# Expert phase: per-expert staging of the first-layer bias for the Gelu activations on the Scalar engine

A Trainium2 kernel in raw Bass, reviewed for correctness before it was run.

## The reference

~~~python
import numpy as np
import jax
import jax.numpy as jnp
def _softmax(x, axis=-1):
    return jax.nn.softmax(x, axis=axis)
def _gelu(x):
    return jax.nn.gelu(x, approximate=True)
def _silu(x):
    return jax.nn.silu(x)
def _sigmoid(x):
    return jax.nn.sigmoid(x)
def _layernorm(x, axis=-1, eps=1e-05):
    m = jnp.mean(x, axis=axis, keepdims=True)
    v = jnp.var(x, axis=axis, keepdims=True)
    return (x - m) / jnp.sqrt(v + eps)
def _scatter_add(tgt, idx, src, axis=0):
    return tgt.at[idx].add(src)
def _segment_sum(src, seg, n):
    return jax.ops.segment_sum(src, seg, n)
kernel_name = 'mk_xattn_ffn_d1_seqx_r8_37946d'
def setup_inputs(seed: int=0):
    np.random.seed(seed)
    _w = jnp.asarray
    def _rec_inputs():
        import jax
        import jax.numpy as jnp
        _rk = jax.random.key(seed)
        x = 7.22e-05 + 1 * jax.random.normal(jax.random.fold_in(_rk, 1), (32, 64, 128), jnp.float32)
        _lenS = 64 - jax.random.randint(jax.random.fold_in(_rk, 7), (32,), 0, max(1, 64 // 4) + 1, jnp.int32)
        _lenS2 = 64 - jax.random.randint(jax.random.fold_in(_rk, 8), (32,), 0, max(1, 64 // 4) + 1, jnp.int32)
        _ctx_1024P = jax.random.normal(jax.random.fold_in(_rk, 11), (32, 16, 128), jnp.float32)
        _ctx_1024c = jax.random.dirichlet(jax.random.fold_in(_rk, 511), 0.3 * jnp.ones((16,), jnp.float32), (32, 64))
        _ctx_1024t = jnp.einsum('bsk,bkd->bsd', _ctx_1024c, _ctx_1024P)
        _ctx_1024t = _ctx_1024t * jax.lax.rsqrt(jnp.mean(jnp.square(_ctx_1024t)) + 1e-12) * 0.953939
        ctx_1024 = 4.13588e-05 + 0.999923 * (_ctx_1024t + 0.3 * jax.random.normal(jax.random.fold_in(_rk, 611), (32, 64, 128), jnp.float32))
        return (x, ctx_1024)
    x, ctx_1024 = _rec_inputs()
    def _L0_xattn_setup():
        import jax, jax.numpy as jnp
        import numpy as np
        import math
        EMBED_DIM = 128
        NUM_HEADS = 16
        HEAD_DIM = EMBED_DIM // NUM_HEADS
        key = jax.random.key(seed)
        ks = jax.random.split(key, 11)
        B, S, D = (4, 256, EMBED_DIM)
        scale = 1.0 / math.sqrt(D)
        inp = {'q': jax.random.normal(ks[0], (B, S, D), dtype=jnp.float32), 'k': jax.random.normal(ks[1], (B, S, D), dtype=jnp.float32), 'v': jax.random.normal(ks[2], (B, S, D), dtype=jnp.float32), 'Wq': jax.random.normal(ks[3], (D, D), dtype=jnp.float32) * scale, 'bq': jnp.zeros((D,), dtype=jnp.float32), 'Wk': jax.random.normal(ks[4], (D, D), dtype=jnp.float32) * scale, 'bk': jnp.zeros((D,), dtype=jnp.float32), 'Wv': jax.random.normal(ks[5], (D, D), dtype=jnp.float32) * scale, 'bv': jnp.zeros((D,), dtype=jnp.float32), 'Wo': jax.random.normal(ks[6], (D, D), dtype=jnp.float32) * scale, 'bo': jnp.zeros((D,), dtype=jnp.float32)}
        return inp
    _L0_xattn_all = _L0_xattn_setup()
    _L0_xattn_in = {k: v for k, v in _L0_xattn_all.items() if k in ('Wq', 'bq', 'Wk', 'bk', 'Wv', 'bv', 'Wo', 'bo')}
    del _L0_xattn_all
    def _L0_ffn_setup():
        import jax, jax.numpy as jnp
        import numpy as np
        B, S, H = (8, 128, 128)
        FF = 512
        E = 8
        TOP_K = 2
        LN_EPS = 1e-12
        def _layernorm(x, w, b):
            mu = jnp.mean(x, axis=-1, keepdims=True)
            var = jnp.mean(jnp.square(x - mu), axis=-1, keepdims=True)
            return (x - mu) * jax.lax.rsqrt(var + LN_EPS) * w + b
        key = jax.random.key(seed)
        ks = jax.random.split(key, 8)
        sc_h = 1.0 / np.sqrt(H)
        sc_ff = 1.0 / np.sqrt(FF)
        return {'hidden_states': jax.random.normal(ks[0], (B, S, H), jnp.float32), 'router_w': jax.random.normal(ks[1], (E, H), jnp.float32) * sc_h, 'router_b': jnp.zeros((E,), jnp.float32), 'w1': jax.random.normal(ks[2], (E, FF, H), jnp.float32) * sc_h, 'b1': jax.random.normal(ks[3], (E, FF), jnp.float32) * 0.01, 'w2': jax.random.normal(ks[4], (E, H, FF), jnp.float32) * sc_ff, 'b2': jax.random.normal(ks[5], (E, H), jnp.float32) * 0.01, 'ln_w': jnp.ones((H,), jnp.float32), 'ln_b': jnp.zeros((H,), jnp.float32)}
    _L0_ffn_all = _L0_ffn_setup()
    _L0_ffn_in = {k: v for k, v in _L0_ffn_all.items() if k in ('router_w', 'router_b', 'w1', 'b1', 'w2', 'b2', 'ln_w', 'ln_b')}
    del _L0_ffn_all
    return {'x': x, 'ctx_1024': ctx_1024, 'L0_xattn_Wq': _L0_xattn_in['Wq'], 'L0_xattn_bq': _L0_xattn_in['bq'], 'L0_xattn_Wk': _L0_xattn_in['Wk'], 'L0_xattn_bk': _L0_xattn_in['bk'], 'L0_xattn_Wv': _L0_xattn_in['Wv'], 'L0_xattn_bv': _L0_xattn_in['bv'], 'L0_xattn_Wo': _L0_xattn_in['Wo'], 'L0_xattn_bo': _L0_xattn_in['bo'], 'L0_ffn_router_w': _L0_ffn_in['router_w'], 'L0_ffn_router_b': _L0_ffn_in['router_b'], 'L0_ffn_w1': _L0_ffn_in['w1'], 'L0_ffn_b1': _L0_ffn_in['b1'], 'L0_ffn_w2': _L0_ffn_in['w2'], 'L0_ffn_b2': _L0_ffn_in['b2'], 'L0_ffn_ln_w': _L0_ffn_in['ln_w'], 'L0_ffn_ln_b': _L0_ffn_in['ln_b']}
def reference(x, ctx_1024, L0_xattn_Wq, L0_xattn_bq, L0_xattn_Wk, L0_xattn_bk, L0_xattn_Wv, L0_xattn_bv, L0_xattn_Wo, L0_xattn_bo, L0_ffn_router_w, L0_ffn_router_b, L0_ffn_w1, L0_ffn_b1, L0_ffn_w2, L0_ffn_b2, L0_ffn_ln_w, L0_ffn_ln_b):
    import jax
    import jax.numpy as jnp
    def _L0_xattn_ref(q, k, v, Wq, bq, Wk, bk, Wv, bv, Wo, bo):
        import jax, jax.numpy as jnp
        import numpy as np
        import math
        EMBED_DIM = 128
        NUM_HEADS = 16
        HEAD_DIM = EMBED_DIM // NUM_HEADS
        B, S, D = q.shape
        H, Hd = (NUM_HEADS, HEAD_DIM)
        qh = (q @ Wq.T + bq).reshape(B, S, H, Hd).transpose(0, 2, 1, 3)
        kh = (k @ Wk.T + bk).reshape(B, S, H, Hd).transpose(0, 2, 1, 3)
        vh = (v @ Wv.T + bv).reshape(B, S, H, Hd).transpose(0, 2, 1, 3)
        scores = jnp.einsum('bhqd,bhkd->bhqk', qh, kh) / math.sqrt(Hd)
        probs = jax.nn.softmax(scores, axis=-1)
        attn = jnp.einsum('bhqk,bhkd->bhqd', probs, vh)
        concat = attn.transpose(0, 2, 1, 3).reshape(B, S, D)
        return concat @ Wo.T + bo
    def _L0_ffn_ref(hidden_states, router_w, router_b, w1, b1, w2, b2, ln_w, ln_b):
        import jax, jax.numpy as jnp
        import numpy as np
        B, S, H = (8, 128, 128)
        FF = 512
        E = 8
        TOP_K = 2
        LN_EPS = 1e-12
        def _layernorm(x, w, b):
            mu = jnp.mean(x, axis=-1, keepdims=True)
            var = jnp.mean(jnp.square(x - mu), axis=-1, keepdims=True)
            return (x - mu) * jax.lax.rsqrt(var + LN_EPS) * w + b
        b, s, h = hidden_states.shape
        flat = hidden_states.reshape(-1, h)
        logits = flat @ router_w.T + router_b
        topk_vals, topk_idx = jax.lax.top_k(logits, TOP_K)
        topk_w = jax.nn.softmax(topk_vals, axis=-1)
        out = jnp.zeros_like(flat)
        n_exp = w1.shape[0]
        for e in range(n_exp):
            cw = jnp.sum(jnp.where(topk_idx == e, topk_w, 0.0), axis=-1)
            y = jax.nn.gelu(flat @ w1[e].T + b1[e], approximate=False)
            y = y @ w2[e].T + b2[e]
            out = out + y * cw[:, None]
        out = out.reshape(b, s, h) + hidden_states
        return _layernorm(out, ln_w, ln_b)
    x = x + _L0_xattn_ref(_layernorm(x, axis=-1), ctx_1024, ctx_1024, L0_xattn_Wq, L0_xattn_bq, L0_xattn_Wk, L0_xattn_bk, L0_xattn_Wv, L0_xattn_bv, L0_xattn_Wo, L0_xattn_bo)
    x = x + _L0_ffn_ref(_layernorm(x, axis=-1), L0_ffn_router_w, L0_ffn_router_b, L0_ffn_w1, L0_ffn_b1, L0_ffn_w2, L0_ffn_b2, L0_ffn_ln_w, L0_ffn_ln_b)
    return x
_drawn_inputs = setup_inputs
def setup_inputs(seed=0):
    import zlib
    import numpy as np
    out = dict(_drawn_inputs(seed))
    spreads = {'L0_xattn_bq': (0.0, 0.1),
     'L0_xattn_bk': (0.0, 2.0),
     'L0_xattn_bv': (0.0, 0.1),
     'L0_xattn_bo': (0.0, 0.1),
     'L0_ffn_router_b': (0.0, 0.1),
     'L0_ffn_ln_w': (1.0, 0.2),
     'L0_ffn_ln_b': (0.0, 0.1)}
    factors = {'L0_ffn_b1': 25.265, 'L0_ffn_b2': 8.0}
    for name, (base, spread) in spreads.items():
        noise = np.random.default_rng([zlib.crc32(name.encode()), seed]).standard_normal(out[name].shape)
        drawn = base * np.exp(spread * noise) if base else spread * noise
        out[name] = jnp.asarray(drawn.astype(out[name].dtype))
    for name, factor in factors.items():
        out[name] = (out[name] * factor).astype(out[name].dtype)
    return out
~~~

## The kernel before

This version passed the check below.

~~~python
from contextlib import ExitStack
import concourse.bass as bass
from concourse import mybir
ALU = mybir.AluOpType
ACT = mybir.ActivationFunctionType
AX = mybir.AxisListType
F32 = mybir.dt.float32
F16 = mybir.dt.float16
BF16 = mybir.dt.bfloat16
P = 128
D = 128
HEADS = 16
HD = D // HEADS
BATCH, SEQ = 32, 64
TOKENS = BATCH * SEQ
PAIRS = TOKENS // P
SLOTS = 3
STAGES = 4
EXPERTS = 8
FF = 512
FC = FF // P
BLOCKS = TOKENS // 512
BT = 512 // P
EPS_OUT = 1e-12
WARM = 10
CHUNK = 4
SCALE = float(HD) ** -0.5
EPS_IN = 1e-5
def attention(nc, x1, w_hi, w_lo, x, ctxT, w4, consts, bo, w_ffn):
    with ExitStack() as stack:
        def sb(name, shape, dt=F32):
            return stack.enter_context(nc.sbuf_tensor(name, shape, dt))
        def pb(name, shape, dt=F32):
            return stack.enter_context(nc.psum_tensor(name, shape, dt))
        def sem(name):
            return stack.enter_context(nc.semaphore(name))
        x_sb = sb("x_sb", [P, PAIRS, D])
        x_res = sb("x_res", [P, PAIRS, D])
        w_raw = sb("w_raw", [P, 2 * EXPERTS, 512])
        ctx_sb = [sb(f"ctx{i}", [P, P]) for i in range(SLOTS)]
        w = sb("w", [P, 4, D])
        cst = sb("cst", [P, P + 11])
        id32, mh, mm, b_col = cst[:, 0:P], cst[:, P:P + 4], cst[:, P + 4:P + 8], cst[:, P + 8:P + 11]
        bq_s = sb("bq_s", [P, 1])
        bo_row = sb("bo_row", [P, D])
        bv_mat = sb("bv_mat", [P, P])
        bvo = sb("bvo", [P, D])
        id16 = sb("id16", [P, P], F16)
        sel = sb("sel", [P, 4, 4, 96], F16)
        stats = sb("stats", [P, PAIRS, 6])
        mv = sb("mv", [P, PAIRS, 2])
        half = sb("half", [P, PAIRS])
        veps = sb("veps", [P, PAIRS])
        rstd = sb("rstd", [P, PAIRS])
        nmr = sb("nmr", [P, PAIRS])
        nmean = sb("nmean", [P, PAIRS])
        xh = [sb(f"xh{i}", [P, D]) for i in range(SLOTS)]
        xr = [sb(f"xr{i}", [P, D]) for i in range(SLOTS)]
        cols = [sb(f"cols{i}", [P, 2, P]) for i in range(SLOTS)]
        qk = [sb(f"qk{i}", [P, 2, P]) for i in range(SLOTS)]
        qk_hi = [sb(f"qk_hi{i}", [P, 2, P], F16) for i in range(SLOTS)]
        qk_lo = [sb(f"qk_lo{i}", [P, 2, P], F16) for i in range(SLOTS)]
        kbd = [sb(f"kbd{i}", [P, 4, P], F16) for i in range(SLOTS)]
        q_stack = [sb(f"q_stack{i}", [P, 4, P], F16) for i in range(SLOTS)]
        k_stack = [sb(f"k_stack{i}", [P, 4, P], F16) for i in range(SLOTS)]
        qbd = [sb(f"qbd{i}", [P, 4, 4, P], F16) for i in range(SLOTS)]
        vbd = [sb(f"vbd{i}", [P, 2, 8, 17]) for i in range(SLOTS)]
        nmax = [sb(f"nmax{i}", [P, 4, 32], F16) for i in range(SLOTS)]
        pT = [sb(f"pT{i}", [P, 4, 256]) for i in range(SLOTS)]
        rden = [sb(f"rden{i}", [P, 8, 2]) for i in range(SLOTS)]
        att = [sb(f"att{i}", [P, 8, 2, HD]) for i in range(SLOTS)]
        psS = pb("psS", [P, 2, 512])
        psT = pb("psT", [P, 2, 512])
        psR = [pb("psRq", [P, 4, P]), pb("psRk", [P, 4, P])]
        psA = pb("psA", [P, 512])
        psV = pb("psV", [P, 512])
        act_warm = sb("act_warm", [P, 1])
        warm = sb("warm", [P, 512], BF16)
        warm_ready = sem("warm_ready")
        x_in = [sem(f"x_in{c}") for c in range(PAIRS // CHUNK)]
        wraw_in = [sem(f"wraw_in{i}") for i in range(4)]
        hi_split = sem("hi_split")
        lo_split = sem("lo_split")
        ctx_in = sem("ctx_in")
        w_in = sem("w_in")
        c_in = sem("c_in")
        const_ready = sem("const_ready")
        pool_const = sem("pool_const")
        stats_raw = sem("stats_raw")
        stats_ready = sem("stats_ready")
        rs = sem("rs")
        bvo_ps = sem("bvo_ps")
        bvo_sb = sem("bvo_sb")
        res_ready = sem("res_ready")
        xh_ready = sem("xh_ready")
        xr_ready = sem("xr_ready")
        colsT = sem("colsT")
        cols_sb = sem("cols_sb")
        qkv_ps = sem("qkv_ps")
        qkv_sb = sem("qkv_sb")
        bd_ready = sem("bd_ready")
        s_ps = sem("s_ps")
        max_ready = sem("max_ready")
        mT_ps = sem("mT_ps")
        rep_ps = sem("rep_ps")
        rep_sb = sem("rep_sb")
        mT_sb = sem("mT_sb")
        qbd_ready = sem("qbd_ready")
        hi_ready = sem("hi_ready")
        t_ps = sem("t_ps")
        exp_ready = sem("exp_ready")
        pv_ps = sem("pv_ps")
        rden_ready = sem("rden_ready")
        att_ready = sem("att_ready")
        out_done = sem("out_done")
        x_t = x.rearrange("(t p) d -> p t d", p=P)
        block = stack.enter_context(nc.Block())
        def steps(engine, step):
            for v in range(STAGES):
                step(v, v)
            with engine.Fori(0, (PAIRS - STAGES) // SLOTS) as i:
                for k in range(SLOTS):
                    step(i * SLOTS + (STAGES + k), STAGES + k, True)
            for v in range(PAIRS, PAIRS + STAGES):
                step(v, v)
        def runs(v0, lag, steady):
            return steady or 0 <= v0 - lag < PAIRS
        @block.sync
        def _(sp):
            sp.dma_start(x_sb[:, 0:CHUNK, :], x_t[:, 0:CHUNK, :]).then_inc(x_in[0], 16)
            sp.dma_start(w[:], w4).then_inc(w_in, 16)
            sp.dma_start(ctx_sb[0][:], ctxT[:, 0:P]).then_inc(ctx_in, 16)
            for c in range(1, PAIRS // CHUNK):
                sp.dma_start(x_sb[:, c * CHUNK:(c + 1) * CHUNK, :],
                             x_t[:, c * CHUNK:(c + 1) * CHUNK, :]).then_inc(x_in[c], 16)
            for v in range(1, PAIRS):
                sp.wait_ge(ctx_in, 16 * v)
                if v >= SLOTS:
                    sp.wait_ge(qkv_ps, v - SLOTS + 1)
                sp.dma_start(ctx_sb[v % SLOTS][:], ctxT[:, v * P:(v + 1) * P]).then_inc(ctx_in, 16)
                if v == 2:
                    for i in range(4):
                        sp.dma_start(w_raw[:, 4 * i:4 * i + 4, :], w_ffn[:, 4 * i:4 * i + 4, :]).then_inc(wraw_in[i], 16)
        @block.gpsimd
        def _(pool):
            g = nc.gpsimd
            g.memset(half[:], -0.5).then_inc(pool_const, 1)
            for i in range(SLOTS):
                g.memset(vbd[i][:], 0.0).then_inc(pool_const, 1)
                g.memset(nmax[i][:], 0.0).then_inc(pool_const, 1)
            pool.wait_ge(pool_const, 1 + 2 * SLOTS)
            for i in range(SLOTS):
                g.memset(k_stack[i][96:P], 1.0).then_inc(pool_const, 1)
            pool.wait_ge(pool_const, 1 + 3 * SLOTS)
            for i in range(SLOTS):
                for b in range(2):
                    g.memset(vbd[i][64 * b:64 * b + 64, b, :, 16:17], 1.0).then_inc(pool_const, 1)
            pool.wait_ge(pool_const, 1 + 5 * SLOTS)
            def rstd_of(c):
                t = slice(c * CHUNK, (c + 1) * CHUNK)
                pool.wait_ge(stats_ready, (c + 1) * CHUNK)
                g.tensor_scalar(veps[:, t], mv[:, t, 1], EPS_IN, 1.0, ALU.add, ALU.mult).then_inc(rs, 1)
                g.tensor_scalar(nmean[:, t], mv[:, t, 0], -1.0, 1.0, ALU.mult, ALU.mult).then_inc(rs, 1)
                pool.wait_ge(rs, 4 * c + 2)
                g.tensor_tensor(rstd[:, t], veps[:, t], half[:, t], ALU.pow).then_inc(rs, 1)
                pool.wait_ge(rs, 4 * c + 3)
                g.tensor_tensor(nmr[:, t], nmean[:, t], rstd[:, t], ALU.mult).then_inc(rs, 1)
                pool.wait_ge(rs, 4 * c + 4)
            def normalise(v, s, reused):
                at = bass.ds(v, 1)
                g.tensor_tensor(xr[s][:], x_sb[:, at, :].rearrange("p a d -> p (a d)"),
                                rstd[:, at].to_broadcast([P, D]), ALU.mult).then_inc(xr_ready, 1)
                if reused:
                    pool.wait_ge(colsT, v - (SLOTS - 1))
                    pool.nop()
                pool.wait_ge(xr_ready, v + 1)
                pool.nop()
                g.tensor_tensor(xh[s][:], xr[s][:], nmr[:, at].to_broadcast([P, D]), ALU.add).then_inc(xh_ready, 1)
            def residual(v):
                at = bass.ds(v, 1)
                g.tensor_tensor(x_res[:, at, :].rearrange("p a d -> p (a d)"),
                                x_sb[:, at, :].rearrange("p a d -> p (a d)"), bvo[:], ALU.add).then_inc(res_ready, 1)
            def low_part(v):
                at = bass.ds(v, 1)
                pool.wait_ge(hi_split, v + 1)
                pool.nop()
                g.tensor_tensor(w_lo[:, at, :].rearrange("p a d -> p (a d)"),
                                w_raw[:, at, :].rearrange("p a d -> p (a d)"),
                                w_hi[:, at, :].rearrange("p a d -> p (a d)"), ALU.subtract).then_inc(lo_split, 1)
            rstd_of(0)
            for v in range(SLOTS):
                normalise(v, v, False)
            for c in range(1, PAIRS // CHUNK):
                rstd_of(c)
            normalise(SLOTS, 0, True)
            pool.wait_ge(bvo_sb, 1)
            with pool.Fori(0, (PAIRS - STAGES) // SLOTS) as i:
                for k in range(SLOTS):
                    residual(i * SLOTS + k)
                    normalise(i * SLOTS + (STAGES + k), (STAGES + k) % SLOTS, True)
                    low_part(i * SLOTS + k)
            for v in range(PAIRS - STAGES, PAIRS):
                residual(v)
                low_part(v)
        @block.vector
        def _(dve):
            v_ = nc.vector
            v_.memset(warm[:], 0.0).then_inc(warm_ready, 1)
            def chunk_stats(c):
                dve.wait_ge(x_in[c], 16)
                for t in range(c * CHUNK, (c + 1) * CHUNK):
                    v_.bn_stats(stats[:, t, :], x_sb[:, t, :]).then_inc(stats_raw, 1)
                for t in range(c * CHUNK, (c + 1) * CHUNK):
                    dve.wait_ge(stats_raw, t + 1)
                    v_.bn_aggr(mv[:, t, :], stats[:, t, :]).then_inc(stats_ready, 1)
            chunk_stats(0)
            dve.wait_ge(c_in, 32)
            v_.tensor_copy(id16[:], id32).then_inc(const_ready, 1)
            v_.memset(sel[:], 0.0).then_inc(const_ready, 1)
            v_.memset(bv_mat[:], 1.0).then_inc(const_ready, 1)
            v_.tensor_scalar(bq_s[:], b_col[:, 0:1], SCALE, None, ALU.mult).then_inc(const_ready, 1)
            dve.wait_ge(const_ready, 4)
            for i, blocks in enumerate(((0, 2), (1,), (0, 1), (2,))):
                for k in blocks:
                    v_.tensor_copy(sel[:, i, :, 32 * k:32 * k + 32],
                                   id16[:].rearrange("p (g c) -> p g c", g=4)).then_inc(const_ready, 1)
            v_.tensor_scalar(bv_mat[:], bv_mat[:], b_col[:, 2:3], None, ALU.mult).then_inc(const_ready, 1)
            dve.wait_ge(bvo_ps, 1)
            v_.tensor_tensor(bvo[:], psV[:, 0:D], bo_row[:], ALU.add).then_inc(bvo_sb, 1)
            for c in range(1, PAIRS // CHUNK):
                chunk_stats(c)
            def step(v, v0, steady=False):
                s = v0 % SLOTS
                s1, s2, s3 = (v0 - 1) % SLOTS, (v0 - 2) % SLOTS, (v0 - 3) % SLOTS
                def largest(h):
                    dve.wait_ge(s_ps, 2 * v - 1 + h)
                    v_.tensor_reduce(nmax[s1][:, 2 * h:2 * h + 2, 0:4],
                                     psS[:, :, 0:256].rearrange("p g (h k) -> p g h k", h=4),
                                     AX.X, ALU.max, negate=True).then_inc(max_ready, 1)
                if runs(v0, 1, steady):
                    largest(0)
                if runs(v0, 2, steady):
                    dve.wait_ge(mT_sb, v - 1)
                    for j in range(4):
                        last = v_.tensor_scalar(qbd[s2][:, :, j, :], q_stack[s2][:], mm[:, j:j + 1], None, ALU.mult)
                    last.then_inc(qbd_ready, 1)
                if runs(v0, 3, steady) or runs(v0, 4, steady):
                    dve.wait_ge(pv_ps, v - 2)
                if runs(v0, 3, steady):
                    pv = psV[:, P:P + 272].rearrange("p (h b c) -> p h b c", h=8, b=2)
                    v_.reciprocal(rden[s3][:], pv[:, :, :, 16]).then_inc(rden_ready, 1)
                if runs(v0, 4, steady):
                    dve.wait_ge(res_ready, v - 3)
                    t = bass.ds(v - 4, 1)
                    v_.tensor_tensor(x1[:, t, :].rearrange("p a d -> p (a d)"), psV[:, 0:D],
                                     x_res[:, t, :].rearrange("p a d -> p (a d)"), ALU.add).then_inc(out_done, 1)
                if runs(v0, 3, steady):
                    dve.wait_ge(rden_ready, v - 2)
                    for h2 in range(2):
                        r = slice(64 * h2, 64 * h2 + 64)
                        for b in range(2):
                            last = v_.tensor_tensor(att[s3][64 * b:64 * b + 64, :, h2, :],
                                                    pv[r, :, b, 8 * h2:8 * h2 + 8],
                                                    rden[s3][r, :, b:b + 1].to_broadcast([64, 8, 8]), ALU.mult)
                    last.then_inc(att_ready, 1)
                if runs(v0, 0, steady):
                    dve.wait_ge(qkv_sb, v + 1)
                    v_.tensor_copy(qk_hi[s][:], qk[s][:]).then_inc(hi_ready, 1)
                    dve.wait_ge(hi_ready, v + 1)
                    v_.tensor_tensor(qk_lo[s][:], qk[s][:], qk_hi[s][:], ALU.subtract)
                    for j in range(4):
                        last = v_.tensor_scalar(kbd[s][:, j, :], qk_hi[s][:, 1, :], mh[:, j:j + 1], None, ALU.mult)
                    last.then_inc(bd_ready, 1)
                if runs(v0, 1, steady):
                    largest(1)
            dve.wait_ge(pool_const, 1 + 5 * SLOTS)
            steps(dve, step)
        @block.scalar
        def _(act):
            a = nc.scalar
            a.dma_start(cst[:], consts).then_inc(c_in, 16)
            a.dma_start(bo_row[:], bo.to_broadcast([P, D])).then_inc(c_in, 16)
            act.wait_ge(pool_const, 1)
            a.activation(act_warm[:], half[:, 0:1], ACT.Exp)
            act.wait_ge(c_in, 32)
            act.wait_ge(const_ready, 11)
            act.wait_ge(pool_const, 1 + 5 * SLOTS)
            for i in range(4):
                act.wait_ge(wraw_in[i], 16)
            def step(v, v0, steady=False):
                s, s1, s2 = v0 % SLOTS, (v0 - 1) % SLOTS, (v0 - 2) % SLOTS
                first, last = runs(v0, 0, steady), runs(v0, 4, steady)
                if first or last:
                    act.wait_ge(colsT, v + 1)
                    c0, c1 = (0 if first else 1), (2 if last else 1)
                    a.copy(cols[s][:, c0:c1, :], psA[:, c0 * P:c1 * P]).then_inc(cols_sb, 1)
                if runs(v0, 2, steady):
                    act.wait_ge(mT_ps, v - 1)
                    a.copy(q_stack[s2][96:P], psR[0][96:P].rearrange("p g q -> p (g q)")[:, 0:256].bitcast(F16)
                           .rearrange("p (g q) -> p g q", g=4)).then_inc(mT_sb, 1)
                if runs(v0, 1, steady):
                    act.wait_ge(rep_ps, v)
                    a.copy(q_stack[s1][0:96], psR[0][0:96])
                    a.copy(k_stack[s1][0:96], psR[1][0:96]).then_inc(rep_sb, 1)
                if first:
                    act.wait_ge(qkv_ps, v + 1)
                    a.activation(qk[s][:, 1, :], psA[:, P:2 * P], ACT.Identity, bias=b_col[:, 1:2])
                    a.activation(qk[s][:, 0, :], psA[:, 0:P], ACT.Identity, bias=bq_s[:, 0:1], scale=SCALE)
                    for b in range(2):
                        r = slice(64 * b, 64 * b + 64)
                        ins = a.copy(vbd[s][r, b, :, 0:16],
                                     psA[r, 2 * P:3 * P].rearrange("p (h c) -> p h c", h=8))
                    ins.then_inc(qkv_sb, 1)
                if runs(v0, 2, steady):
                    act.wait_ge(t_ps, v - 1)
                    a.activation(pT[s2][:].rearrange("p g q -> p (g q)"), psT[:].rearrange("p a q -> p (a q)"),
                                 ACT.Exp).then_inc(exp_ready, 1)
                if runs(v0, 3, steady):
                    at = bass.ds(v - 3, 1)
                    a.copy(w_hi[:, at, :].rearrange("p a d -> p (a d)"),
                           w_raw[:, at, :].rearrange("p a d -> p (a d)")).then_inc(hi_split, 1)
            steps(act, step)
        @block.tensor
        def _(pe):
            t_ = nc.tensor
            pe.wait_ge(warm_ready, 1)
            for _ in range(WARM):
                t_.matmul(psS[:, 0, :], warm[:, 0:P], warm[:], start=True, stop=True)
            pe.wait_ge(w_in, 16)
            pe.wait_ge(const_ready, 11)
            t_.matmul(psV[:, 0:D], bv_mat[:], w[:, 3, :], start=True, stop=True).then_inc(bvo_ps, 1)
            def scores(v, v0, h):
                s1 = (v0 - 1) % SLOTS
                if h == 0:
                    pe.wait_ge(bd_ready, v)
                if v0 > 1 or h:
                    pe.wait_ge(max_ready, 2 * v - 2 + h)
                for gl in range(2):
                    g0 = 32 * (2 * h + gl)
                    for b in range(2):
                        c = slice(64 * b, 64 * b + 64)
                        last = t_.matmul(psS[c, gl, 0:256], qk_hi[s1][g0:g0 + 32, 0, c],
                                         kbd[s1][g0:g0 + 32, :, c], start=True, stop=True)
                last.then_inc(s_ps, 1)
            def step(v, v0, steady=False):
                s, s1, s2, s3, s4 = (v0 % SLOTS, (v0 - 1) % SLOTS, (v0 - 2) % SLOTS, (v0 - 3) % SLOTS,
                                     (v0 - 4) % SLOTS)
                if runs(v0, 0, steady) or runs(v0, 4, steady):
                    if v0 > 0 and runs(v0, 1, steady):
                        pe.wait_ge(qkv_sb, v)
                    if not runs(v0, 1, steady) and v0 > PAIRS:
                        pe.wait_ge(cols_sb, v)
                    if runs(v0, 0, steady):
                        pe.wait_ge(xh_ready, v + 1)
                        last = t_.transpose(psA[:, 0:P], xh[s][:], id32)
                    if runs(v0, 4, steady):
                        pe.wait_ge(att_ready, v - 3)
                        last = t_.transpose(psA[:, P:2 * P], att[s4][:].rearrange("p h b c -> p (h b c)"), id32)
                    last.then_inc(colsT, 1)
                if runs(v0, 2, steady):
                    pe.wait_ge(max_ready, 2 * v - 2)
                    if v0 > 2:
                        pe.wait_ge(mT_sb, v - 2)
                    mT = psR[0][96:P].rearrange("p g q -> p (g q)")[:, 0:256].bitcast(F16)
                    for g in range(4):
                        last = t_.transpose(mT[:, P * g:P * g + P], nmax[s2][:, g, :], id16[:])
                    last.then_inc(mT_ps, 1)
                if runs(v0, 1, steady):
                    scores(v, v0, 0)
                    if v0 > 1:
                        pe.wait_ge(rep_sb, v - 1)
                    for i in range(2):
                        for g in range(4):
                            t_.matmul(psR[i][0:96, g, :], sel[:, 2 * i, g, :], qk_hi[s1][:, i, :],
                                      start=True, stop=False)
                            last = t_.matmul(psR[i][0:96, g, :], sel[:, 2 * i + 1, g, :], qk_lo[s1][:, i, :],
                                             start=False, stop=True)
                    last.then_inc(rep_ps, 1)
                if runs(v0, 3, steady):
                    pe.wait_ge(exp_ready, v - 2)
                    if v0 > 3:
                        pe.wait_ge(att_ready, v - 3)
                    for hp in range(8):
                        last = t_.matmul(psV[:, P + 34 * hp:P + 34 * hp + 34],
                                         pT[s3][:, hp // 2, P * (hp % 2):P * (hp % 2) + P],
                                         vbd[s3][:, :, hp, :], start=True, stop=True)
                if runs(v0, 4, steady):
                    pe.wait_ge(cols_sb, v + 1)
                    last = t_.matmul(psV[:, 0:P], cols[s][:, 1, :], w[:, 3, :], start=True, stop=True)
                if runs(v0, 3, steady) or runs(v0, 4, steady):
                    last.then_inc(pv_ps, 1)
                if runs(v0, 0, steady):
                    pe.wait_ge(cols_sb, v + 1)
                    pe.wait_ge(ctx_in, 16 * v + 16)
                    t_.matmul(psA[:, 0:P], w[:, 0, :], cols[s][:, 0, :], start=True, stop=True)
                    t_.matmul(psA[:, P:2 * P], w[:, 1, :], ctx_sb[s][:], start=True, stop=True)
                    t_.matmul(psA[:, 2 * P:3 * P], ctx_sb[s][:], w[:, 2, :], start=True, stop=True).then_inc(qkv_ps, 1)
                if runs(v0, 1, steady):
                    scores(v, v0, 1)
                if runs(v0, 2, steady):
                    pe.wait_ge(qbd_ready, v - 1)
                    if v0 > 2:
                        pe.wait_ge(exp_ready, v - 2)
                    for g in range(4):
                        for b in range(2):
                            c = slice(64 * b, 64 * b + 64)
                            last = t_.matmul(psT[c, g // 2, 256 * (g % 2):256 * (g % 2) + 256],
                                             k_stack[s2][:, g, c], qbd[s2][:, g, :, c], start=True, stop=True)
                    last.then_inc(t_ps, 1)
            steps(pe, step)
def experts(nc, x1, w_hi, w_lo, rows, cols, b1, b2, out):
    with ExitStack() as stack:
        def sb(name, shape, dt=F32):
            return stack.enter_context(nc.sbuf_tensor(name, shape, dt))
        def pb(name, shape, dt=F32):
            return stack.enter_context(nc.psum_tensor(name, shape, dt))
        def sem(name):
            return stack.enter_context(nc.semaphore(name))
        row_sb = sb("row_sb", [P, 2 * D + 2 * EXPERTS])
        ln_w, ln_b = row_sb[:, 0:D], row_sb[:, D:2 * D]
        r_b, iota = row_sb[:, 2 * D:2 * D + EXPERTS], row_sb[:, 2 * D + EXPERTS:]
        col_sb = sb("col_sb", [P, P + EXPERTS])
        id32, r_w = col_sb[:, 0:P], col_sb[:, P:]
        b1_sb = sb("b1_sb", [P, EXPERTS, FC])
        b2_sb = sb("b2_sb", [EXPERTS, D])
        half = sb("f_half", [P, PAIRS])
        mraw = sb("mraw", [P, PAIRS, 6])
        mv = sb("f_mv", [P, PAIRS, 2])
        veps = sb("f_veps", [P, PAIRS])
        rstd = sb("f_rstd", [P, PAIRS])
        oraw = sb("oraw", [P, PAIRS, 6])
        omv = sb("omv", [P, PAIRS, 2])
        oveps = sb("oveps", [P, PAIRS])
        orstd = sb("orstd", [P, PAIRS])
        acc = sb("acc", [P, PAIRS, D])
        xT = sb("xT", [P, TOKENS])
        xT_hi = sb("xT_hi", [P, TOKENS], F16)
        xT_lo = sb("xT_lo", [P, TOKENS], F16)
        logits = sb("logits", [P, PAIRS, EXPERTS])
        top = sb("top", [P, PAIRS, 8])
        top_i = sb("top_i", [P, PAIRS, 8], mybir.dt.uint32)
        top_f = sb("top_f", [P, PAIRS, 2])
        gap = sb("gap", [P, PAIRS])
        ratio = sb("ratio", [P, PAIRS])
        denom = sb("denom", [P, PAIRS])
        wt = sb("wt", [P, PAIRS, 2])
        one_hot = [sb(f"one_hot{i}", [P, PAIRS, EXPERTS]) for i in range(2)]
        cw = sb("cw", [P, PAIRS, EXPERTS])
        cwT = sb("cwT", [EXPERTS, TOKENS])
        h = [sb(f"h{i}", [P, FC, 512]) for i in range(2)]
        h_hi = [sb(f"h_hi{i}", [P, FC, 512], F16) for i in range(2)]
        h_lo = [sb(f"h_lo{i}", [P, FC, 512], F16) for i in range(2)]
        res = sb("res", [P, BT, D])
        psH = pb("psH", [P, FC, 512])
        psY = pb("psY", [P, 2, BT, D])
        psL = pb("psL", [P, PAIRS, EXPERTS])
        psC = pb("psC", [EXPERTS, 4 * P])
        row_in = sem("row_in")
        col_in = sem("col_in")
        bias_in = sem("bias_in")
        half_set = sem("half_set")
        raw_done = sem("raw_done")
        mv_ready = sem("mv_ready")
        veps_ready = sem("veps_ready")
        rstd_ready = sem("f_rstd_ready")
        x2_ready = sem("x2_ready")
        x2T_ps = sem("x2T_ps")
        xT_ready = sem("xT_ready")
        xhi_ready = sem("xhi_ready")
        xlo_ready = sem("xlo_ready")
        logits_ps = sem("logits_ps")
        route = sem("route")
        gap_ready = sem("gap_ready")
        ratio_ready = sem("ratio_ready")
        cw_ready = sem("cw_ready")
        cwT_ps = sem("cwT_ps")
        cwT_ready = sem("cwT_ready")
        b2_ps = sem("b2_ps")
        b2_used = sem("b2_used")
        h_ps = sem("h_ps")
        gelu_ready = sem("gelu_ready")
        hhi_ready = sem("hhi_ready")
        split_ready = sem("split_ready")
        y_ps = sem("y_ps")
        y_added = sem("y_added")
        oraw_done = sem("oraw_done")
        omv_ready = sem("omv_ready")
        oveps_ready = sem("oveps_ready")
        orstd_ready = sem("orstd_ready")
        fin_done = sem("fin_done")
        x1b_ready = sem("x1b_ready")
        y_out = sem("y_out")
        stored = sem("stored")
        def tile(a, t):
            return a[:, t, :]
        block = stack.enter_context(nc.Block())
        @block.sync
        def _(sp):
            sp.dma_start(col_sb[:], cols).then_inc(col_in, 16)
            sp.dma_start(row_sb[:], rows.to_broadcast([P, 2 * D + 2 * EXPERTS])).then_inc(row_in, 16)
            sp.dma_start(b1_sb[:], b1).then_inc(bias_in, 16)
            sp.dma_start(b2_sb[:], b2).then_inc(bias_in, 16)
            out_t = out.rearrange("(t p) d -> p t d", p=P)
            for k in range(BLOCKS):
                sp.wait_ge(y_out, BT * (k + 1))
                sp.dma_start(out_t[:, BT * k:BT * k + BT, :], x1[:, BT * k:BT * k + BT, :]).then_inc(stored, 16)
            sp.wait_ge(stored, 16 * BLOCKS)
        @block.gpsimd
        def _(pool):
            g = nc.gpsimd
            g.memset(half[:], -0.5).then_inc(half_set, 1)
            for k in range(BLOCKS):
                t = slice(BT * k, BT * k + BT)
                pool.wait_ge(mv_ready, BT * (k + 1))
                g.tensor_scalar(veps[:, t], mv[:, t, 1], EPS_IN, 1.0, ALU.add, ALU.mult).then_inc(veps_ready, 1)
                pool.wait_ge(half_set, 1)
                pool.wait_ge(veps_ready, k + 1)
                g.tensor_tensor(rstd[:, t], veps[:, t], half[:, t], ALU.pow).then_inc(rstd_ready, 1)
            pool.wait_ge(row_in, 16)
            pool.wait_ge(x2_ready, PAIRS)
            for t in range(PAIRS):
                g.tensor_tensor(tile(x1, t), tile(x1, t), ln_b, ALU.add).then_inc(x1b_ready, 1)
            for k in range(BLOCKS):
                t = slice(BT * k, BT * k + BT)
                pool.wait_ge(omv_ready, BT * (k + 1))
                g.tensor_scalar(oveps[:, t], omv[:, t, 1], EPS_OUT, 1.0, ALU.add, ALU.mult).then_inc(oveps_ready, 1)
                pool.wait_ge(oveps_ready, k + 1)
                g.tensor_tensor(orstd[:, t], oveps[:, t], half[:, t], ALU.pow).then_inc(orstd_ready, 1)
        @block.vector
        def _(dve):
            v = nc.vector
            def split_x(k):
                dve.wait_ge(xT_ready, k + 1)
                c = slice(512 * k, 512 * k + 512)
                v.tensor_copy(xT_hi[:, c], xT[:, c]).then_inc(xhi_ready, 1)
                dve.wait_ge(xhi_ready, k + 1)
                v.tensor_tensor(xT_lo[:, c], xT[:, c], xT_hi[:, c], ALU.subtract).then_inc(xlo_ready, 1)
            for t in range(PAIRS):
                v.bn_stats(mraw[:, t, :], tile(x1, t)).then_inc(raw_done, 1)
            for t in range(PAIRS):
                dve.wait_ge(raw_done, t + 1)
                v.bn_aggr(mv[:, t, :], mraw[:, t, :]).then_inc(mv_ready, 1)
            for k in range(BLOCKS):
                dve.wait_ge(rstd_ready, k + 1)
                for t in range(BT * k, BT * k + BT):
                    v.tensor_scalar(tile(acc, t), tile(x1, t), mv[:, t, 0:1], rstd[:, t:t + 1],
                                    ALU.subtract, ALU.mult).then_inc(x2_ready, 1)
                if k:
                    split_x(k - 1)
            split_x(BLOCKS - 1)
            dve.wait_ge(row_in, 16)
            dve.wait_ge(logits_ps, BLOCKS)
            v.tensor_tensor(logits[:], psL[:], r_b.unsqueeze(1).to_broadcast([P, PAIRS, EXPERTS]),
                            ALU.add).then_inc(route, 1)
            dve.wait_ge(route, 1)
            for t in range(PAIRS):
                v.max(top[:, t, :], logits[:, t, :]).then_inc(route, 1)
            for t in range(PAIRS):
                dve.wait_ge(route, 2 + t)
                v.max_index(top_i[:, t, :], top[:, t, :], logits[:, t, :]).then_inc(route, 1)
            n = 1 + 2 * PAIRS
            v.tensor_tensor(gap[:], top[:, :, 1], top[:, :, 0], ALU.subtract).then_inc(gap_ready, 1)
            dve.wait_ge(route, n)
            v.tensor_copy(top_f[:], top_i[:, :, 0:2]).then_inc(route, 1)
            dve.wait_ge(route, n + 1)
            for i in range(2):
                v.tensor_tensor(one_hot[i][:], top_f[:, :, i:i + 1].to_broadcast([P, PAIRS, EXPERTS]),
                                iota.unsqueeze(1).to_broadcast([P, PAIRS, EXPERTS]), ALU.is_equal).then_inc(route, 1)
            dve.wait_ge(ratio_ready, 1)
            v.tensor_scalar(denom[:], ratio[:], 1.0, None, ALU.add).then_inc(route, 1)
            dve.wait_ge(route, n + 4)
            v.reciprocal(wt[:, :, 0], denom[:]).then_inc(route, 1)
            dve.wait_ge(route, n + 5)
            v.tensor_tensor(wt[:, :, 1], wt[:, :, 0], ratio[:], ALU.mult).then_inc(route, 1)
            dve.wait_ge(route, n + 6)
            for i in range(2):
                v.tensor_tensor(one_hot[i][:], one_hot[i][:], wt[:, :, i:i + 1].to_broadcast([P, PAIRS, EXPERTS]),
                                ALU.mult).then_inc(route, 1)
            dve.wait_ge(route, n + 8)
            v.tensor_tensor(cw[:], one_hot[0][:], one_hot[1][:], ALU.add).then_inc(cw_ready, 1)
            for k in range(BLOCKS):
                dve.wait_ge(b2_ps, k + 1)
                v.tensor_tensor(acc[:, BT * k:BT * k + BT, :], acc[:, BT * k:BT * k + BT, :], psY[:, k % 2],
                                ALU.add).then_inc(b2_used, 1)
            def split(item, k):
                for c in range(FC):
                    dve.wait_ge(gelu_ready, item * FC + (c + 1))
                    if k > 1 or not isinstance(item, int) or item > 1:
                        if c == 0:
                            dve.wait_ge(y_ps, item - 1)
                    v.tensor_copy(h_hi[k % 2][:, c, :], h[k % 2][:, c, :]).then_inc(hhi_ready, 1)
                    dve.wait_ge(hhi_ready, item * FC + (c + 1))
                    v.tensor_tensor(h_lo[k % 2][:, c, :], h[k % 2][:, c, :], h_hi[k % 2][:, c, :],
                                    ALU.subtract).then_inc(split_ready, 1)
            def add(item, e, k):
                dve.wait_ge(y_ps, item + 1)
                for t in range(BT * k, BT * k + BT):
                    last = v.scalar_tensor_tensor(tile(acc, t), psY[:, k % 2, t % BT, :],
                                                  cw[:, t, bass.ds(e, 1)], tile(acc, t), ALU.mult, ALU.add)
                last.then_inc(y_added, 1)
            for k in range(BLOCKS):
                split(k, k)
                if k:
                    add(k - 1, 0, k - 1)
                else:
                    dve.wait_ge(b2_used, BLOCKS)
            with dve.Fori(1, EXPERTS) as e:
                for k in range(BLOCKS):
                    split(e * BLOCKS + k, k + 2)
                    dve.wait_ge(y_added, e * BLOCKS + (k - 4))
                    add(e * BLOCKS + (k - 1), e - 1 if k == 0 else e, (k - 1) % BLOCKS)
            add(EXPERTS * BLOCKS - 1, EXPERTS - 1, BLOCKS - 1)
            dve.wait_ge(y_added, EXPERTS * BLOCKS)
            for t in range(PAIRS):
                v.bn_stats(oraw[:, t, :], tile(acc, t)).then_inc(oraw_done, 1)
            for t in range(PAIRS):
                dve.wait_ge(oraw_done, t + 1)
                v.bn_aggr(omv[:, t, :], oraw[:, t, :]).then_inc(omv_ready, 1)
            dve.wait_ge(x1b_ready, PAIRS)
            m = 0
            for k in range(BLOCKS):
                dve.wait_ge(orstd_ready, k + 1)
                for t in range(BT * k, BT * k + BT):
                    v.tensor_scalar(tile(acc, t), tile(acc, t), omv[:, t, 0:1], orstd[:, t:t + 1],
                                    ALU.subtract, ALU.mult).then_inc(fin_done, 1)
                for t in range(BT * k, BT * k + BT):
                    dve.wait_ge(fin_done, 2 * BT * k + t % BT + 1)
                    v.tensor_tensor(tile(acc, t), tile(acc, t), ln_w, ALU.mult).then_inc(fin_done, 1)
                for t in range(BT * k, BT * k + BT):
                    dve.wait_ge(fin_done, 2 * BT * k + BT + t % BT + 1)
                    v.tensor_tensor(tile(x1, t), tile(x1, t), tile(acc, t), ALU.add).then_inc(y_out, 1)
        @block.scalar
        def _(act):
            a = nc.scalar
            for k in range(BLOCKS):
                act.wait_ge(x2T_ps, k + 1)
                a.copy(xT[:, 512 * k:512 * k + 512], psH[:, k, :]).then_inc(xT_ready, 1)
            act.wait_ge(gap_ready, 1)
            a.activation(ratio[:], gap[:], ACT.Exp).then_inc(ratio_ready, 1)
            for k in range(BLOCKS):
                act.wait_ge(cwT_ps, k + 1)
                a.copy(cwT[:, 512 * k:512 * k + 512], psC[:]).then_inc(cwT_ready, 1)
            act.wait_ge(bias_in, 32)
            def gelu(item, e, k, reused):
                for c in range(FC):
                    act.wait_ge(h_ps, item * FC + (c + 1))
                    if reused:
                        act.wait_ge(split_ready, (item - 2) * FC + (c + 1))
                    a.activation(h[k % 2][:, c, :], psH[:, c, :], ACT.Gelu,
                                 bias=b1_sb[:, bass.ds(e, 1), c]).then_inc(gelu_ready, 1)
            for k in range(BLOCKS):
                gelu(k, 0, k, k >= 2)
            with act.Fori(1, EXPERTS) as e:
                for k in range(BLOCKS):
                    gelu(e * BLOCKS + k, e, k, True)
        @block.tensor
        def _(pe):
            t_ = nc.tensor
            pe.wait_ge(col_in, 16)
            for k in range(BLOCKS + 1):
                if k < BLOCKS:
                    for t in range(BT * k, BT * k + BT):
                        pe.wait_ge(x2_ready, t + 1)
                        last = t_.transpose(psH[:, k, P * (t % BT):P * (t % BT) + P], tile(acc, t), id32)
                    last.then_inc(x2T_ps, 1)
                if k > 0:
                    pe.wait_ge(xT_ready, k)
                    for t in range(BT * k - BT, BT * k):
                        last = t_.matmul(psL[:, t, :], xT[:, P * t:P * t + P], r_w, start=True, stop=True)
                    last.then_inc(logits_ps, 1)
            pe.wait_ge(cw_ready, 1)
            pe.wait_ge(bias_in, 32)
            for k in range(BLOCKS):
                if k:
                    pe.wait_ge(cwT_ready, k)
                for t in range(BT * k, BT * k + BT):
                    last = t_.transpose(psC[:, P * (t % BT):P * (t % BT) + P], cw[:, t, :], id32)
                last.then_inc(cwT_ps, 1)
                pe.wait_ge(cwT_ready, k + 1)
                if k >= 2:
                    pe.wait_ge(b2_used, k - 1)
                for t in range(BT * k, BT * k + BT):
                    last = t_.matmul(psY[:, k % 2, t % BT, :], cwT[:, P * t:P * t + P], b2_sb[:], start=True, stop=True)
                last.then_inc(b2_ps, 1)
            def hidden(item, e, k, first):
                tok = slice(512 * k, 512 * k + 512)
                for c in range(FC):
                    if not first:
                        pe.wait_ge(gelu_ready, (item - 1) * FC + (c + 1))
                    w1_hi = w_hi[:, bass.ds(2 * e, 1), P * c:P * c + P].rearrange("p a f -> p (a f)")
                    w1_lo = w_lo[:, bass.ds(2 * e, 1), P * c:P * c + P].rearrange("p a f -> p (a f)")
                    t_.matmul(psH[:, c, :], w1_hi, xT_hi[:, tok], start=True, stop=False)
                    t_.matmul(psH[:, c, :], w1_hi, xT_lo[:, tok], start=False, stop=False)
                    t_.matmul(psH[:, c, :], w1_lo, xT_hi[:, tok], start=False, stop=True).then_inc(h_ps, 1)
            def output(item, e, k, reused):
                if reused:
                    pe.wait_ge(y_added, item - 1)
                for t in range(BT):
                    r = slice(P * t, P * t + P)
                    for c in range(FC):
                        if t == 0:
                            pe.wait_ge(split_ready, item * FC + (c + 1))
                        w2_hi = w_hi[:, bass.ds(2 * e + 1, 1), P * c:P * c + P].rearrange("p a f -> p (a f)")
                        w2_lo = w_lo[:, bass.ds(2 * e + 1, 1), P * c:P * c + P].rearrange("p a f -> p (a f)")
                        y = psY[:, k % 2, t, :]
                        t_.matmul(y, h_hi[k % 2][:, c, r], w2_hi, start=c == 0, stop=False)
                        t_.matmul(y, h_hi[k % 2][:, c, r], w2_lo, start=False, stop=False)
                        last = t_.matmul(y, h_lo[k % 2][:, c, r], w2_hi, start=False, stop=c == FC - 1)
                last.then_inc(y_ps, 1)
            pe.wait_ge(xlo_ready, BLOCKS)
            for k in range(BLOCKS):
                hidden(k, 0, k, k == 0)
                if k == 1:
                    pe.wait_ge(b2_used, BLOCKS)
                if k:
                    output(k - 1, 0, k - 1, k > 2)
            with pe.Fori(1, EXPERTS) as e:
                for k in range(BLOCKS):
                    hidden(e * BLOCKS + k, e, k, False)
                    output(e * BLOCKS + (k - 1), e - 1 if k == 0 else e, (k - 1) % BLOCKS, True)
            output(EXPERTS * BLOCKS - 1, EXPERTS - 1, BLOCKS - 1, True)
def xattn_moe_kernel(nc, x, ctxT, w4, consts, bo, w_ffn, rows, cols, b1, b2, out):
    with ExitStack() as stack:
        x1 = stack.enter_context(nc.sbuf_tensor("x1", [P, PAIRS, D], F32))
        w_hi = stack.enter_context(nc.sbuf_tensor("w_hi", [P, 2 * EXPERTS, 512], F16))
        w_lo = stack.enter_context(nc.sbuf_tensor("w_lo", [P, 2 * EXPERTS, 512], F16))
        attention(nc, x1, w_hi, w_lo, x, ctxT, w4, consts, bo, w_ffn)
        experts(nc, x1, w_hi, w_lo, rows, cols, b1, b2, out)
def kernel(**inputs):
    import numpy as np
    import concourse.bacc as bacc
    from concourse.bass_utils import run_bass_kernel_spmd
    d = {name: np.asarray(a) for name, a in inputs.items()}
    att = {name: d["L0_xattn_" + name] for name in ("Wq", "Wk", "Wv", "Wo", "bq", "bk", "bv", "bo")}
    ffn = {name: d["L0_ffn_" + name] for name in
           ("router_w", "router_b", "w1", "b1", "w2", "b2", "ln_w", "ln_b")}
    p = np.arange(P)
    eye = np.eye(P, dtype=np.float32)
    own_group = ((p[:, None] // HD) % 4 == np.arange(4)).astype(np.float32)
    own_row = (np.where(p[:, None] < 96, (p[:, None] // HD) % 4, p[:, None] - 96) == np.arange(4)).astype(np.float32)
    w1 = ffn["w1"].transpose(2, 0, 1)
    w2 = ffn["w2"].transpose(2, 0, 1).reshape(FC, P, EXPERTS, D).transpose(1, 2, 0, 3).reshape(P, EXPERTS, FF)
    arrays = {
        "x_rows": d["x"].reshape(TOKENS, D),
        "ctxT": d["ctx_1024"].reshape(TOKENS, D).T,
        "w4": np.stack([att[name].T for name in ("Wq", "Wk", "Wv", "Wo")], 1),
        "consts": np.concatenate([eye, own_group, own_row] + [att[b].reshape(D, 1) for b in ("bq", "bk", "bv")], 1),
        "bo": att["bo"].reshape(1, D),
        "w_ffn": np.stack([w1, w2], 2).reshape(P, 2 * EXPERTS, FF),
        "rows": np.concatenate([ffn["ln_w"], ffn["ln_b"], ffn["router_b"],
                                np.arange(EXPERTS, dtype=np.float32)]).reshape(1, -1),
        "cols": np.concatenate([eye, ffn["router_w"].T], 1),
        "b1": ffn["b1"].reshape(EXPERTS, FC, P).transpose(2, 0, 1),
        "b2": ffn["b2"],
    }
    arrays = {name: np.ascontiguousarray(a) for name, a in arrays.items()}
    nc = bacc.Bacc("TRN2", target_bir_lowering=False, num_devices=1)
    args = [nc.dram_tensor(name, a.shape, mybir.dt.from_np(a.dtype), kind="ExternalInput").ap()
            for name, a in arrays.items()]
    out = nc.dram_tensor("out", (TOKENS, D), F32, kind="ExternalOutput").ap()
    xattn_moe_kernel(nc, *args, out)
    r = run_bass_kernel_spmd(nc, [arrays], core_ids=[0])
    return r.results[0]["out"].reshape(BATCH, SEQ, D)
~~~

## The change

The Gelu activations took their bias column from `b1_sb` through a register-held offset on each of the sixteen activations of an expert. This version copies the expert's four bias columns once into a small tile, `b1_now`, at the first token block. The sixteen activations then use fixed addresses. A new semaphore, `bias_set`, makes the activations wait until the copy has landed.

~~~diff
--- before.py
+++ after.py
@@ -421,8 +421,9 @@
         r_b, iota = row_sb[:, 2 * D:2 * D + EXPERTS], row_sb[:, 2 * D + EXPERTS:]
         col_sb = sb("col_sb", [P, P + EXPERTS])
         id32, r_w = col_sb[:, 0:P], col_sb[:, P:]
         b1_sb = sb("b1_sb", [P, EXPERTS, FC])
+        b1_now = sb("b1_now", [P, FC])
         b2_sb = sb("b2_sb", [EXPERTS, D])
         half = sb("f_half", [P, PAIRS])
         mraw = sb("mraw", [P, PAIRS, 6])
         mv = sb("f_mv", [P, PAIRS, 2])
@@ -457,8 +458,9 @@
         psC = pb("psC", [EXPERTS, 4 * P])
         row_in = sem("row_in")
         col_in = sem("col_in")
         bias_in = sem("bias_in")
+        bias_set = sem("bias_set")
         half_set = sem("half_set")
         raw_done = sem("raw_done")
         mv_ready = sem("mv_ready")
         veps_ready = sem("veps_ready")
@@ -641,14 +643,17 @@
                 act.wait_ge(cwT_ps, k + 1)
                 a.copy(cwT[:, 512 * k:512 * k + 512], psC[:]).then_inc(cwT_ready, 1)
             act.wait_ge(bias_in, 32)
             def gelu(item, e, k, reused):
+                if k == 0:
+                    a.copy(b1_now[:], b1_sb[:, bass.ds(e, 1), :].rearrange("p a c -> p (a c)")).then_inc(bias_set, 1)
+                    act.wait_ge(bias_set, e + 1)
                 for c in range(FC):
                     act.wait_ge(h_ps, item * FC + (c + 1))
                     if reused:
                         act.wait_ge(split_ready, (item - 2) * FC + (c + 1))
                     a.activation(h[k % 2][:, c, :], psH[:, c, :], ACT.Gelu,
-                                 bias=b1_sb[:, bass.ds(e, 1), c]).then_inc(gelu_ready, 1)
+                                 bias=b1_now[:, c:c + 1]).then_inc(gelu_ready, 1)
             for k in range(BLOCKS):
                 gelu(k, 0, k, k >= 2)
             with act.Fori(1, EXPERTS) as e:
                 for k in range(BLOCKS):
~~~

## The check

The check is the build for the chip, then a run in the instruction-level simulator with its race detector on. The run must end, and the outputs must be finite and agree with the reference within bounds. The ways it can end:

A. it passes
B. a data race: two accesses to the same memory (SBUF, PSUM or DRAM) that nothing orders, a PSUM bank conflict among them
C. a semaphore race: a wait that different increments can meet, or an increment or clear that is not ordered with a wait and can change what the wait sees
D. deadlock or hang: instructions wait on each other for ever, whether the build finds the cycle, the simulator stops, or the run times out
E. NaN or inf turns up in an output or on the way
F. wrong values: finite, but they differ from the reference by more than the check allows
G. a read of memory that was never written or still holds another tile's data, or an access out of bounds
H. the build refuses the kernel: no space, an operand or instruction that the hardware rules do not allow, or a check of the builder such as low-precision accumulation
I. the chip stops the program with an error

## The review, before the run

The change touches one engine program (Scalar, in `experts`), one new 16-byte-per-partition tile and one new semaphore.

**Overwrite of `b1_now` (least trusted place).** The tile has one slot. The copy runs when `k == 0`, so expert e+1 overwrites what expert e's last activations read.
- Program order on Scalar is: item 4e+3, c = 3 activation (reads `b1_now[:, 3:4]`), then the copy for e+1 (writes all four columns).
- Nothing is waited on between them. The copy comes before that trip's `act.wait_ge(h_ps, ...)`.
- The waits before the previous item's activations prove little. `h_ps` at item 4e+3 implies only that item 4e+2's Gelu of the same chunk is done. `split_ready` there reaches back to item 4e+1.
- So no semaphore orders the last Gelus of expert e before the copy. What orders them is the Scalar queue, which the Trainium skill (TensorE: Matmul & The Clock Gate) calls strict FIFO.
- This is write-after-read within one engine. The later copy must first read `b1_sb` and pass through the pipe before it writes, while the earlier Gelu was issued ahead of it.
- The same-engine hazard that the Trainium skill measures (VectorE: DVE Perf Modes) is read-after-write, where the reader can overtake a landing write. The reverse direction needs a later write to overtake an earlier read.
- The passing version never has both a read and a later write of one tile on Scalar, so it does not show how the detector treats this pair. A detector that demands an observed completion for every same-engine conflict would report it at e = 1.

**Read after write of `b1_now`.** The copy carries `.then_inc(bias_set, 1)`, and `act.wait_ge(bias_set, e + 1)` stands before the first activation. This direction is closed. It matches the idiom on Vector with `hhi_ready`.

**`bias_set` counts.** There is one increment for e = 0 in the unrolled part and one per trip of `act.Fori(1, EXPERTS)`, eight in all. The waits ask for 1 through 8. At each wait exactly e+1 increments have been issued and all of them are needed, so no other increment can meet it. Only Scalar increments or waits on it.

**Copy-to-copy overwrite.** Copy e was observed through `bias_set` before expert e's activations, so it is ordered before copy e+1.

**Source.** `b1_sb` is loaded by DMA. `act.wait_ge(bias_in, 32)` precedes every copy and covers both DMAs on that semaphore. Nobody writes `b1_sb` later.

**Shapes and indices.**
- `b1_sb[:, bass.ds(e, 1), :]` is [128, 1, 4], and the rearrange makes it [128, 4], equal to `b1_now`.
- `b1_now[:, c:c + 1]` is [128, 1] fp32, the form a bias needs.
- Column c of expert e is the value the old code read. `e` is a Python 0 in the prologue, which `bass.ds` accepted there before.

**Deadlock.** The copy waits on nothing. The added wait is satisfied by the instruction just before it. `h_ps`, `gelu_ready`, `split_ready` and `y_ps` counts are unchanged.

**Space.** The expert phase uses about 75 KB per partition plus 40 KB for `x1`, `w_hi` and `w_lo`. Another 16 bytes fits. One more semaphore fits too.

**Operand rules.** It is an fp32 SBUF-to-SBUF copy on Scalar with 4-byte alignment. PSUM is not involved, so no bank pairing changes. Copy is filler in every activation set, so Gelu and Copy can share a table.

**Numerics.** An fp32 copy into an fp32 tile leaves the bias as it was. All four columns are written before any is read, so nothing uninitialised is read.

The one open point is the unguarded overwrite. Issue order on a single FIFO engine covers it physically, and the guarded direction is the one that normally needs a semaphore. The balance is narrowly for a pass.

Chances: A 0.56, B 0.39, C 0.01, D 0.01, E 0.005, F 0.01, G 0.005, H 0.01, I 0.00.

Forecast: A

## The result

The version failed with a data race.

~~~text
RaceCondition: Single-core race (core 0)
WRITE(b1_now) without proper synchronization with prior op READ(b1_now) which is Activation instruction #190, but this WRITE is only synchronized with Activation instructions through #189.
Prior Instruction I-2136 : ACT Activation wait:S[split_ready]>=5 out=[dt.float32@h1_set:[[2048, 128], [1, 512]]] in=[dt.float32@psH_set:[[2048, 128], [1, 512]], dt.float32@b1_now_set:[[4, 128], [1, 1]], 1, 0] func=ActivationFunctionType.Gelu  update:S[gelu_ready]++1
Current Instruction I-2151 : ACT TensorCopy out=[dt.float32@b1_now_set:[[4, 128], [1, 4]]] in=[dt.float32@b1_sb_set:R[Activation_tmp_2156][[32, 128], [1, 4]]]  update:S[bias_set]++1
~~~

## The repair

A later version passed the same check. Against the failing version:

~~~diff
--- before.py
+++ after.py
@@ -645,6 +645,8 @@
             act.wait_ge(bias_in, 32)
             def gelu(item, e, k, reused):
                 if k == 0:
+                    if not isinstance(e, int):
+                        act.wait_ge(gelu_ready, item * FC)
                     a.copy(b1_now[:], b1_sb[:, bass.ds(e, 1), :].rearrange("p a c -> p (a c)")).then_inc(bias_set, 1)
                     act.wait_ge(bias_set, e + 1)
                 for c in range(FC):
~~~

## Why

**The fault.** The change replaces a table that is only read after its load, `b1_sb`, with a one-slot tile that Scalar both writes and reads, `b1_now`. At the first block of each expert, `a.copy(b1_now[:], ...)` overwrites all four columns. The previous expert's Gelus read those columns through `bias=b1_now[:, c:c + 1]`. No wait on the way to the copy shows that the last of those reads have finished.

**Placing the two instructions.** The prior instruction carries `wait:S[split_ready]>=5` and writes `h1_set`.
- The wait value is `(item - 2) * FC + (c + 1)`, with FC = 4. It equals 5 only for item 3, c = 0. In the loop the smallest value is (4 - 2)·4 + 1 = 9.
- Item 3 has k = 3, so its output is `h[1]`, which agrees with the message. This is the first Gelu of the last block of expert 0, in the unrolled part.
- The current instruction reads `b1_sb` at a register-held offset, so it is the copy inside `act.Fori(1, EXPERTS)`. A later trip would already have observed item 3, so this is trip e = 1.

**Why "through #189".** Before item 3, c = 3, Scalar waits for `h_ps` ≥ 16.
- Tensor issues the matmuls for that increment after `pe.wait_ge(gelu_ready, (item - 1) * FC + (c + 1))`, which is 12. Scalar therefore knows that all of items 0 to 2 are done and nothing later.
- The `split_ready` waits of item 3 reach only item 1.
- Item 2, c = 3 is the last covered Gelu, and item 3, c = 0 is the next instruction.
- A count of Scalar's program agrees. It has 2 DMAs, 1 warm-up, 164 attention instructions, 9 in the expert phase before the first copy, that copy, and 12 Gelus. The sum is 189. That DMAs are counted is inferred from this agreement.

The first wait that would cover item 3 is the one on `bias_set` for this copy. It comes after the copy in program order. The other three Gelus of item 3 stand in the same position; the message names only the first. By the same arithmetic each later trip has the same gap, which the run did not report.

`bias_set` orders a copy before the Gelus that read it and before the next copy, but not those Gelus before the next copy.

**The repair.** The line that removes the fault is `act.wait_ge(gelu_ready, item * FC)`, placed before the copy. With k = 0, item is 4e, so the wait asks for 16e.
- Every Gelu increments `gelu_ready` once, only Scalar issues them, and exactly 16e have been issued at that point. All of them must therefore have completed, the four unobserved reads included.
- This is a true completion wait, because each increment is attached to the reading activation. It cures the missing order rather than silencing the report.
- It cannot block for ever, since all it waits for are earlier instructions of the same engine.
- The guard `if not isinstance(e, int)` skips e = 0, where nothing has read or written `b1_now` before.

The `bias_set` wait, the DMA wait on `bias_in`, the shapes and the tile sizes have nothing to do with the fault, and the repair leaves them as they were.

**Not settled.** The runs do not show whether the simulated values were wrong, since the race was reported first.

## On a chip

Nothing shown settles it: no run on a chip is given, and the Trainium skill's measured same-engine hazard (VectorE: DVE Perf Modes) is a read after a write, not a write after a read. The skill also calls Scalar's queue strict FIFO, which makes harm look unlikely, but it measures back-to-back ACTIVATEs as overlapping by about 93 ns (ScalarE: Activation LUTs), so issue order alone is not shown to protect the bias.

## The review in hindsight

The review named the cause and chose another letter. It called the overwrite of `b1_now` the least trusted place and worked out that "`h_ps` at item 4e+3 implies only that item 4e+2's Gelu of the same chunk is done". It even wrote that a strict detector "would report it at e = 1". The tool's #189 and #190 match that arithmetic.

The step that went wrong is the closing one: "Issue order on a single FIFO engine covers it physically". It took a queue's issue order as proof that a read has finished before a later write lands. For this pair the check asked for an order that a semaphore shows, and the review had just established that "no semaphore orders the last Gelus of expert e before the copy".

The remark that the passing version has no read followed by a write of one tile on Scalar is right, but it left the question open rather than favouring a pass. The new pair had no precedent of passing unguarded.

The code gave a hint on other engines. On GpSimd, `xr[s]` is read by the `xh` operation and written again three tokens tiles later, and `pool.wait_ge(xr_ready, v + 1)` in the two steps between observes a later GpSimd instruction first. That same-engine reuse passed with a completion observed.

## What to carry to other kernels

When a change stages data into a small tile that one engine both writes and reads in a loop, check two orders: the write before its reads, and the last reads before the next write. For the second, count which completions the engine has actually observed when it reaches the write; here the nearest wait was one block short. In this run the race detector did not accept program order on Scalar as that proof, and a wait on the readers' own completion semaphore, for a count that needs every earlier reader, closed the gap.
